# A change to a kernel

A Trainium2 kernel in raw Bass. Each change is traced through the code before it is run; then its result is given, and at the end why.

## The inputs

The reference program's inputs, by name, type and shape:

~~~text
x: float32 [2, 256, 256]
ctx_1024: float32 [2, 4096, 256]
mask_1x1xSxS2_if1: int32 [1, 1, 256, 4096]
mask_SxS2_ff0: float32 [256, 4096]
L0_xattn_Wq: float32 [256, 256]
L0_xattn_bq: float32 [256]
L0_xattn_Wk: float32 [256, 256]
L0_xattn_bk: float32 [256]
L0_xattn_Wv: float32 [256, 256]
L0_xattn_bv: float32 [256]
L0_xattn_Wo: float32 [256, 256]
L0_xattn_bo: float32 [256]
L0_attn_norm_w: float32 [256]
L0_attn_in_w: float32 [1024, 256]
L0_attn_in_b: float32 [1024]
L0_attn_dwa_k: float32 [512, 1, 4]
L0_attn_dwa_b: float32 [512]
L0_attn_A: float32 [512, 16]
L0_attn_Bm: float32 [16, 512]
L0_attn_sym_k: float32 [512, 1, 9]
L0_attn_sym_b: float32 [512]
L0_attn_pw_w: float32 [512, 512]
L0_attn_pw_b: float32 [512]
L0_attn_ha_w: float32 [256, 512]
L0_attn_ha_b: float32 [256]
L0_attn_hb_w: float32 [256, 512]
L0_attn_hb_b: float32 [256]
L0_attn_fuse_w: float32 [512, 512]
L0_attn_fuse_b: float32 [512]
L0_attn_out_w: float32 [256, 512]
L0_attn_out_b: float32 [256]
L0_ffn_ln1_g: float32 [256]
L0_ffn_ln1_b: float32 [256]
L0_ffn_w1: float32 [1024, 256]
L0_ffn_b1: float32 [1024]
L0_ffn_ln2_g: float32 [1024]
L0_ffn_ln2_b: float32 [1024]
L0_ffn_w2: float32 [256, 1024]
L0_ffn_b2: float32 [256]
L1_xattn_Wq: float32 [256, 256]
L1_xattn_bq: float32 [256]
L1_xattn_Wk: float32 [256, 256]
L1_xattn_bk: float32 [256]
L1_xattn_Wv: float32 [256, 256]
L1_xattn_bv: float32 [256]
L1_attn_Wq: float32 [256, 1024]
L1_attn_Wk: float32 [256, 1024]
L1_attn_Wv: float32 [256, 1024]
L1_attn_Wo: float32 [1024, 256]
L1_ffn_expert_embeddings: float32 [8, 256]
L1_ffn_first_linear: float32 [8, 512, 256]
L1_ffn_second_linear: float32 [8, 256, 512]
~~~

## The kernel

This version passes the check below. Parts that the changes do not touch are left out, as marked.

~~~python
import itertools
from contextlib import ExitStack
import numpy as np
import concourse.bass as bass
from concourse import mybir
F32 = mybir.dt.float32
BF16 = mybir.dt.bfloat16
I32 = mybir.dt.int32
ALU = mybir.AluOpType
ACT = mybir.ActivationFunctionType
AX = mybir.AxisListType
P = 128
B, S, S2, D = 2, 256, 4096, 256
T = B * S
TT = T // P
CT = D // P
H, DH = 16, 16
G = 4
# ... lines 19 to 21 left out
CH = 512
NCH = S2 // CH
ROWS = 6 * DH
KROWS = ROWS + 3
# ... lines 26 to 28 left out
Q_PARTS = (0, 1, 2, 0, 1, 0)
# ... lines 30 to 41 left out
COLS = {"bq": 2, "bk": 2, "in_b": 8, "dwa_b": 4, "sym_b": 4, "pw_b": 4, "ha_b": 2, "hb_b": 2,
        "fuse_b": 4, "norm_w": 2, "dwa_k": 16, "sym_k": 36, "bq1": 2, "bk1": 2}
ROW_NAMES = {"bo": 256, "out_b": 256, "g1": 256, "b1": 256, "w1b": 1024, "g2": 1024, "b2": 1024,
             "w2b": 256, "bv": 256, "bv1": 256}
GROUPS = B * (H // 4)
QUARTERS = 4
# ... lines 48 to 56 stand in the diff
    for name, n in sizes.items():
        out[name] = at
        at += n
    return out, at
COL_AT, N_COLS = offsets(COLS)
ROW_AT, N_ROWS = offsets(ROW_NAMES)
CONST_AT, N_CONSTS = offsets(CONSTS)
N_FFN_ROWS = ROW_AT["bv"]
def ring_slots():
    turn = itertools.count()
    keys, values, exps, tops, contexts = {}, {}, {}, {}, {}
    for c in range(NCH + LAG):
        for i in range(2):
            if c < NCH:
                keys[0, c, i] = next(turn)
            if c >= LAG:
                values[0, c - LAG, i] = next(turn)
    for pair in range(2):
        tops[0, pair] = next(turn)
    for gg in range(GROUPS):
# ... lines 77 to 101 left out
def build(nc, t):
    ctx = ExitStack()
    with ctx:
        arena = ctx.enter_context(nc.sbuf_tensor("arena", [P, 53120], F32))
        psum = ctx.enter_context(nc.psum_tensor("psum", [P, 8, 512], F32))
        def sem(name):
            return ctx.enter_context(nc.semaphore(name))
        def f32(at, n):
            return arena[:, at:at + n]
        def b16(at, n):
            return arena[:, at:at + n // 2].bitcast(BF16)
        KST = [b16(8192 * i, 16384).rearrange("p (j n) -> p j n", j=G) for i in range(2)]
        CTX = [f32(16384 + 1024 * i, 1024).rearrange("p (c n) -> p c n", c=CT) for i in range(SLOTS)]
        K32 = [f32(22528 + 512 * i, 512) for i in range(3)]
# ... lines 116 to 118 left out
        MASKB = b16(33296, 8192).rearrange("p (t n) -> p t n", t=2)
        QST = b16(37392, 8192).rearrange("p (h n) -> p h n", h=H)
        PR = [f32(41488 + 1024 * i, 1024) for i in range(4)]
        KPT = [b16(45584 + 768 * i, 1536).rearrange("p (r n) -> p r n", r=3) for i in range(3)]
        CTXS = f32(47888, 256)
        X = f32(48144, 1024).rearrange("p (t c) -> p t c", t=TT)
        PVS = f32(49168, 256)
        CTXN = f32(49424, 1024).rearrange("p (t c) -> p t c", t=TT)
        at = 50448
        IDENT = f32(at, 128); at += 128
        IDENTB = b16(at, 128); at += 64
        COLT = f32(at, N_COLS); at += N_COLS
        BV = f32(at, 256); at += 256
        MX = [f32(at + 32 * i, 32) for i in range(2)]; at += 64
        ONESB2 = b16(at, 2); at += 1
        M8 = f32(at, 8); at += 8
        MR = f32(at, 8); at += 8
        MPART = b16(at, 24).rearrange("p (m r) -> p m r", r=3); at += 12
        RINV = f32(at, 8).rearrange("p (t j) -> p t j", t=2); at += 8
        BN = f32(at, 48); at += 48
# ... lines 139 to 150 stand in the diff
        WV = f32(52608, 512).rearrange("p (c f) -> p c f", c=CT)
        def col(name, i):
            return COLT[:, COL_AT[name] + i:COL_AT[name] + i + 1]
# ... lines 154 to 191 left out
        UH = f32(26624, 4096).rearrange("p (t f) -> p t f", t=TT)
# ... lines 193 to 215 left out
        PM = [f32(at, 512).rearrange("p (t n) -> p t n", t=2) for at in (40960, 41472, 46096, 46608)]
# ... lines 217 to 243 left out
        at = 52096
# ... lines 245 to 252 left out
        ESUM = f32(at, 4); at += 4
# ... lines 254 to 256 left out
        FSUM = f32(at, 64); at += 64
# ... lines 258 to 264 left out
        kparts = nc.dram_tensor("kparts", [B, 3, D, S2], BF16, kind="Internal").ap()
        qparts = nc.dram_tensor("qparts", [3, D, T], BF16, kind="Internal").ap()
# ... lines 267 to 276 stand in the diff
        ln_var = sem("ln_var")
        ln_sd = sem("ln_sd")
        h_ready = sem("h_ready")
        ht_psum = sem("ht_psum")
# ... lines 281 to 287 stand in the diff
        k_split = sem("k_split")
        k_low = sem("k_low")
        k_stored = [sem(f"k_stored{i}") for i in range(3)]
        k_stacked = [[sem(f"k_stacked{i}_{q}") for q in range(QUARTERS)] for i in range(2)]
        ring_filled = sem("ring_filled")
        ring_drained = sem("ring_drained")
        s_ready = sem("s_ready")
        s_maxed = sem("s_maxed")
        m_step = sem("m_step")
        pv_done = sem("pv_done")
        pv_copied = sem("pv_copied")
# ... lines 299 to 305 stand in the diff
            b_out x_ready
            c_padded c_in c_in_copied c_a_weights c_conv_b c_sigmoid c_silu c_a c_a_copied
# ... lines 308 to 317 left out
        on = {name: sem(name) for name in SIGNALS}
        def by_part_of(ap):
# ... lines 320 to 326 stand in the diff
            return t["ctxT"][b].rearrange("(c p) n -> p c n", p=P)[:, :, c * CH:(c + 1) * CH]
        @block.sync
# ... lines 329 to 346 stand in the diff
                b, g = gg // GPB, gg % GPB
# ... lines 348 to 396 stand in the diff
                first_values_done(c + 2)
                load_ctx(1, c, 0)
            for gg in range(GROUPS - 2):
# ... lines 400 to 417 left out
            def load(dst, src, name):
                sp.dma_start(dst, src).then_inc(on[name], 16)
# ... lines 420 to 428 left out
            load(WO, by_part("woT"), "rows_loaded")
            load(WOUT, by_part("woutT"), "rows_loaded")
            load(ROWS_T, t["rows"][:, 0:N_FFN_ROWS].broadcast_to((P, N_FFN_ROWS)), "rows_loaded")
            sp.wait_ge(on["w_quantised"], 6)
            for dst, name in ((WHA, "whaT"), (WHB, "whbT"), (WFU, "wfuT")):
                load(dst, by_part(name), "mix_loaded")
# ... lines 435 to 441 stand in the diff
            sp.wait_ge(on["c_habm"], 1)
            load(CONST, t["consts"], "const_loaded")
            sp.wait_ge(on["c_fuse"], 4)
            load(CTXK[0], t["ctx"][0].rearrange("(k p) c -> p k c", p=P), "ctxk_loaded0")
            sp.wait_ge(on["c_out"], 4)
            def load_mask(n):
                unit, half = n // 2, n % 2
# ... lines 449 to 476 left out
            sp.dma_start(t["out"].rearrange("(t p) c -> p t c", p=P), X).then_inc(out_stored, 16)
            sp.wait_ge(out_stored, 16)
        @block.gpsimd
        def _(pool):
            nc.gpsimd.memset(IDENT, 0.0).then_inc(built, 1)
            nc.gpsimd.memset(IDENTB, 0.0).then_inc(built, 1)
            nc.gpsimd.memset(ONES, 1.0).then_inc(built, 1)
            nc.gpsimd.memset(ONESB2, 1.0).then_inc(built, 1)
            pool.wait_ge(built, 4)
            for m in (IDENT, IDENTB):
                nc.gpsimd.affine_select(out=m, in_=m, compare_op=ALU.not_equal, fill=1.0, base=0,
# ... lines 488 to 497 stand in the diff
            pool.wait_ge(on["c_padded"], 2)
            nc.gpsimd.memset(AWK, 0.0).then_inc(on["c_a_weights"], 1)
            nc.gpsimd.memset(ABIAS, 0.0).then_inc(on["c_a_weights"], 1)
            pool.wait_ge(on["c_a_weights"], 2)
            pool.wait_ge(on["bm_loaded"], 48)
# ... lines 503 to 509 left out
            for piece in range(16):
                pool.wait_ge(on["f_rope_part"], 3 * (piece + 1))
                i, half = piece % 8 // 2, piece % 2
# ... lines 513 to 520 left out
        def _(act):
            def load_ctx(c):
                act.dma_start(CTX[c], ctx_chunk(0, c)).then_inc(ctx_loaded[c], 16)
            def load_mask(i):
# ... lines 525 to 544 stand in the diff
                if r >= 3:
                    act.wait_ge(k_stored[r % 3], 16 * (r // 3))
                bias = COLT[:, COL_AT["bk"] + f:COL_AT["bk"] + f + 1]
                nc.scalar.activation(KPT[r % 3][:, 0, :], ring_bank(slot), ACT.Identity, bias=bias).then_inc(k_copied, 1)
                nc.scalar.activation(K32[r % 3], ring_bank(slot), ACT.Identity, bias=bias).then_inc(ring_drained, 1)
            def copy_values(b, c, i):
                slot, kc = VALUE_AT[b, c, i], 4 * c + 2 * i
                act.wait_ge(ring_filled, slot + 1)
                nc.scalar.activation(V[:, kc:kc + 2, :, 0:DH],
                                     ring_bank(slot).rearrange("p (o h d) -> p o h d", o=2, h=H),
                                     ACT.Copy).then_inc(ring_drained, 1)
            def copy_tops(gg):
                for pair in range(2):
                    slot, b, j = TOP_AT[gg, pair], gg // GPB, G * (gg % GPB) + 2 * pair
                    act.wait_ge(ring_filled, slot + 1)
                    nc.scalar.activation(QST[ROWS:KROWS, j:j + 2, b * S:(b + 1) * S],
                                         ring_heads(slot)[ROWS:KROWS], ACT.Copy).then_inc(ring_drained, 1)
            def exps(step):
                for pair in range(2):
                    slot = EXP_AT[step, pair]
                    act.wait_ge(ring_filled, slot + 1)
                    if pair == 0 and step >= 4:
                        act.wait_ge(pv_done, step - 3)
                    nc.scalar.activation(PR[step % 4][:, pair * CH:(pair + 1) * CH], ring_bank(slot), ACT.Exp)\
                      .then_inc(ring_drained, 1)
            def copy_weighed(gg):
# ... lines 571 to 573 left out
                nc.scalar.activation(PVS, PV, ACT.Copy).then_inc(pv_copied, 1)
            def copy_context(gg):
                slot = CONTEXT_AT[gg]
                act.wait_ge(ring_filled, slot + 1)
# ... lines 578 to 590 stand in the diff
                    if m == KC // 2 - 1 and gg + 1 < GROUPS:
                        copy_tops(gg + 1)
# ... lines 593 to 605 left out
            def root():
                sqrts[0] += 1
                act.wait_ge(ln_var, sqrts[0])
                nc.scalar.activation(SD[:, 0:4], SD[:, 4:8], ACT.Sqrt).then_inc(ln_sd, 1)
            turns = [1]
            def copy_turned(dst, scale=None):
                for c in range(CT):
                    act.wait_ge(ht_psum, CT * turns[0] + c + 1)
                    if scale is None:
                        nc.scalar.activation(dst[:, c, :], psum[:, 6 + c, :], ACT.Copy).then_inc(ht_ready, 1)
                    else:
                        nc.scalar.activation(dst[:, c, :], psum[:, 6 + c, :], ACT.Identity,
                                             scale=col(scale, c)).then_inc(ht_ready, 1)
# ... lines 619 to 670 left out
            for n in range(8):
                act.wait_ge(on["d_hidden"], n + 1)
                part = UH[:, n // 2, n % 2 * 512:(n % 2 + 1) * 512]
# ... lines 674 to 694 left out
            for w in range(4):
                act.wait_ge(on["e_bias"], w + 1)
                signal(nc.scalar.activation(PE1[w % 2], PE1[w % 2], ACT.Exp, bias=ENB[:, w:w + 1],
                                            accum_out=ESUM[:, w:w + 1]), "e_exp")
# ... lines 699 to 711 left out
            def head_exps(n):
# ... lines 713 to 716 left out
                for qt in range(2):
                    seen = keys(n, qt)
                    signal(nc.scalar.activation(PM[n % 4][:, qt, 0:seen], src[:, qt, 0:seen], ACT.Exp, scale=DM ** -0.5,
                                                bias=FNB[:, 2 * n + qt:2 * n + qt + 1],
                                                accum_out=FSUM[:, 2 * n + qt:2 * n + qt + 1]), "f_exp")
# ... lines 722 to 751 left out
        def _(dve):
            dve.wait_ge(x_loaded, 16)
            for i in range(TT):
                nc.vector.bn_stats(BN[:, 6 * i:6 * i + 6], X[:, i, :]).then_inc(ln_step, 1)
# ... lines 756 to 760 left out
            nc.vector.tensor_scalar(SD[:, 4:8], mean[:, :, 1], 1e-5, None, ALU.add).then_inc(ln_var, 1)
            dve.wait_ge(ln_sd, 1)
            nc.vector.reciprocal(SD[:, 4:8], SD[:, 0:4]).then_inc(ln_step, 1)
            dve.wait_ge(ln_step, 2 * TT + 1)
# ... lines 765 to 792 stand in the diff
                if half == 0:
                    dve.wait_ge(mask_loaded[qt], 32)
                at = slice(half * 2 * CH, (half + 1) * 2 * CH)
                nc.vector.tensor_scalar(MASKB[:, qt, at], MASKI[:, qt, at], 0.0, MASKED, ALU.is_equal, ALU.mult)\
                  .then_inc(mask_step, 1)
            def row_tops(n):
                g, i = divmod(n, UNITS)
                col = QUARTERS * (i % 8) + i // 8
                dve.wait_ge(s_ready, n + 1)
                nc.vector.tensor_reduce(MX[g % 2][:, col:col + 1], unit_banks(n).rearrange("p b n -> p (b n)"),
                                        AX.X, ALU.max).then_inc(s_maxed, 1)
            def split_max(g):
                n = 5 * g
                dve.wait_ge(s_maxed, UNITS * (g + 1))
# ... lines 807 to 813 left out
                nc.vector.scalar_tensor_tensor(out=MR, in0=M8, scalar=-1.0, in1=MPART[:, :, 0],
                                               op0=ALU.mult, op1=ALU.subtract).then_inc(m_step, 1)
                dve.wait_ge(m_step, n + 3)
                nc.vector.tensor_copy(MPART[:, :, 1], MR).then_inc(m_step, 1)
                dve.wait_ge(m_step, n + 4)
                nc.vector.tensor_tensor(MPART[:, :, 2], MR, MPART[:, :, 1], ALU.subtract).then_inc(m_step, 1)
# ... lines 820 to 825 stand in the diff
                dve.wait_ge(norm_step, n + 1)
                out = CTXN[:, 2 * b:2 * b + 2, G * DH * g:G * DH * (g + 1)].rearrange("p t (j d) -> p t j d", j=G)
                nc.vector.tensor_tensor(out, turned[:, :, :, 0:DH],
                                        RINV.unsqueeze(3).broadcast_to((P, 2, G, DH)), ALU.mult)\
                  .then_inc(norm_step, 1)
                dve.wait_ge(norm_step, n + 2)
                flat = CTXN[:, 2 * b:2 * b + 2, G * DH * g:G * DH * (g + 1)]
                bv = BV[:, G * DH * g:G * DH * (g + 1)].unsqueeze(1).broadcast_to((P, 2, G * DH))
                nc.vector.tensor_tensor(flat, flat, bv, ALU.add).then_inc(norm_step, 1)
# ... lines 835 to 840 left out
            def quantise_weights():
                dve.wait_ge(on["raw_loaded"], 32)
# ... lines 843 to 851 left out
                for n, (w, tw) in enumerate(((W1RAW, TW1), (W2RAW, TW2))):
# ... lines 853 to 855 left out
                    dve.wait_ge(signal, 3 * n + 1)
                    nc.vector.tensor_scalar(w, w, ROUND, 1.0, ALU.subtract, ALU.min).then_inc(signal, 1)
# ... lines 858 to 873 stand in the diff
                for i in range(2):
                    if c < NCH:
# ... lines 876 to 878 left out
                    for _ in range(UNITS_AT[c] // 2 - (c < NCH)):
                        row_tops(n)
                        if n == UNITS - 1:
                            split_max(0)
                        n += 1
            for step in range(GROUPS * KC):
                n = step + UNITS + AHEAD
                if n < GROUPS * UNITS:
                    row_tops(n)
                    if n % UNITS == UNITS - 1:
                        split_max(n // UNITS)
                gg, k = divmod(step, KC)
                if k == 5 and gg:
                    normalise(gg - 1)
                if k % 2 == 1 and step >= 3:
                    before = divmod(step // 2 - 1, KC // 2)
# ... lines 895 to 900 left out
            def root():
                roots[0] += 1
                dve.wait_ge(ln_sd, roots[0])
                mark(nc.vector.reciprocal(SD[:, 4:8], SD[:, 0:4]))
                done()
            def deviation(factor=1.0, eps=1e-5):
# ... lines 907 to 910 left out
                ins.then_inc(ln_var, 1)
# ... lines 912 to 933 left out
            for i in range(TT):
                centred(HS, X, i).then_inc(h_ready, 1)
            dve.wait_ge(h_ready, 2 * TT)
# ... lines 937 to 993 left out
            dve.wait_ge(on["rows_loaded"], 48)
# ... lines 995 to 1009 left out
            for n in range(8):
                i, half = n // 2, n % 2
# ... lines 1012 to 1043 left out
            for i in range(TT):
                centred(HLE, X, i).then_inc(h_ready, 1)
# ... lines 1046 to 1048 left out
            def mask_scores(w):
                for n in range(8):
                    half = n // 4
                    if n % 4 == 0:
                        dve.wait_ge(on[f"mask1_loaded{half}"], 16 * (w + 1))
# ... lines 1054 to 1066 left out
                nc.vector.tensor_tensor(ENB[:, one], CQ[:, one], ET[:, one], ALU.subtract).then_inc(on["e_bias"], 1)
# ... lines 1068 to 1088 left out
            for i in range(TT):
                centred(HLE, X, i).then_inc(h_ready, 1)
# ... lines 1091 to 1093 left out
            for piece in range(16):
                which, i, half = piece // 8, piece % 8 // 2, piece % 2
# ... lines 1096 to 1104 left out
                part = on["f_rope_part"]
                nc.vector.tensor_tensor(T2[piece % 2][:, :, 0:DM // 2], src[:, :, DM // 2:DM], lo, ALU.mult)\
                  .then_inc(part, 1)
                nc.vector.tensor_tensor(T2[piece % 2][:, :, DM // 2:DM], src[:, :, 0:DM // 2], hi, ALU.mult)\
                  .then_inc(part, 1)
                nc.vector.tensor_tensor(out, src, c, ALU.mult).then_inc(part, 1)
# ... lines 1111 to 1128 left out
            def scale_exps(n):
# ... lines 1130 to 1132 left out
                for qt in range(2):
                    part = PM[n % 4][:, qt, 0:keys(n, qt)]
# ... lines 1135 to 1156 left out
            for i in range(TT):
                centred(HLE, X, i).then_inc(h_ready, 1)
# ... lines 1159 to 1181 left out
            nc.vector.tensor_tensor(gap, best2, best1, ALU.subtract).then_inc(on["g_logits"], 1)
# ... lines 1183 to 1208 left out
            for i in range(TT):
                dve.wait_ge(on["g_sel"], i + 1)
                nc.vector.tensor_tensor(SELW[:, i], SEL[:, i],
                                        weights[:, i, :].unsqueeze(2).broadcast_to((P, E, CAP)), ALU.mult)\
# ... lines 1213 to 1215 left out
                nc.vector.tensor_copy(SELT[:, k, :], psum[:, [0, 1, 0, 1][k], :]).then_inc(on["g_selt_copied"], 1)
            for i in range(TT):
                dve.wait_ge(on["g_out"], i + 1)
# ... lines 1219 to 1239 stand in the diff
            def project_keys(b, c, f):
                slot, n = KEY_AT[b, c, f], load_number(b, c, 0)
                pe.wait_ge(ctx_loaded[n % SLOTS], 16 * (n // SLOTS + 1))
                ring_free(slot)
                for k in range(CT):
                    last = nc.tensor.matmul(ring_bank(slot), WK[:, k, f * P:(f + 1) * P], CTX[n % SLOTS][:, k, :],
                                            start=(k == 0), stop=(k == CT - 1))
                last.then_inc(ring_filled, 1)
            def project_values(b, c, i):
                slot, n = VALUE_AT[b, c, i], load_number(b, c, b)
                pe.wait_ge(ctx_loaded[n % SLOTS], 16 * (n // SLOTS + 1))
# ... lines 1251 to 1257 left out
            def scores(n, masked):
                g, i = divmod(n, UNITS)
                quarter, j, qt, b = i // 8, i % 8 // 2, i % 2, g // GPB
                if n >= 2:
                    pe.wait_ge(s_maxed, n - 1)
                if i % 8 == 0:
                    pe.wait_ge(k_stacked[g % 2][quarter], 96 * (g // 2 + 1))
                q = QST[0:ROWS, G * (g % GPB) + j, b * S + qt * P:b * S + (qt + 1) * P]
                for half in range(2):
                    at = slice((2 * quarter + half) * CH, (2 * quarter + half + 1) * CH)
                    out = unit_banks(n)[:, half, :]
                    last = nc.tensor.matmul(out, q, KST[g % 2][0:ROWS, j, at], start=True, stop=not masked,
                                            skip_group_check=True)
                    if masked:
                        last = nc.tensor.matmul(out, IDENTB, MASKB[:, qt, at], start=False, stop=True,
                                                skip_group_check=True)
                last.then_inc(s_ready, 1)
# ... lines 1275 to 1284 left out
            def turned_scores(step, masked):
                gg, kc = divmod(step, KC)
                b, g = divmod(gg, GPB)
                if kc == 0:
                    pe.wait_ge(ring_drained, TOP_AT[gg, 1] + 1)
                    pe.wait_ge(kones_loaded[gg % 2], 16)
# ... lines 1291 to 1305 left out
            def weigh_values(step):
# ... lines 1307 to 1309 left out
                pe.wait_ge(ring_drained, EXP_AT[step, 1] + 1)
# ... lines 1311 to 1316 left out
            def turn_context(gg):
# ... lines 1318 to 1320 left out
                for qt in range(2):
                    last = nc.tensor.transpose(ring_bank(slot)[:, qt * P:(qt + 1) * P], PVS[:, qt * P:(qt + 1) * P],
                                               IDENT)
                last.then_inc(ring_filled, 1)
# ... lines 1325 to 1331 stand in the diff
                            scores(n, masked)
                            n += 1
                        project_values(0, c - LAG, i)
                        for _ in range(UNITS_AT[c] // 2 - (c < NCH)):
                            scores(n, masked)
                            n += 1
                turn_max(0)
                for gg in range(GROUPS):
                    for m in range(KC // 2):
                        if m == KC // 2 - 1 and gg + 1 < GROUPS:
                            turn_max(gg + 1)
                        for step in (KC * gg + 2 * m, KC * gg + 2 * m + 1):
                            turned_scores(step, masked)
                            if step + UNITS + AHEAD < GROUPS * UNITS:
                                scores(step + UNITS + AHEAD, masked)
                        if keys_at(gg, m):
                            project_keys(1, *keys_at(gg, m))
                        if gg and m == 1:
                            turn_context(gg - 1)
                        if gg or m:
# ... lines 1352 to 1355 left out
                        if gg + 1 == GROUPS and m == KC // 4:
                            pe.wait_ge(on["w_summed"], 2)
                            pe.wait_ge(s_maxed, GROUPS * UNITS)
                            nc.tensor.matmul(psum[:, 0, 0:2], ONES, WSUM, start=True, stop=True)\
                              .then_inc(on["w_total"], 1)
# ... lines 1361 to 1380 stand in the diff
                attend(True)
            with pe.Else():
                attend(False)
            turns = [1]
            def turn(src, need, sem_=None):
                pe.wait_ge(ht_ready, CT * turns[0])
                for c in range(CT):
# ... lines 1388 to 1392 left out
                    last.then_inc(ht_psum, 1)
                turns[0] += 1
            def turned():
                pe.wait_ge(ht_ready, CT * turns[0])
# ... lines 1397 to 1413 left out
            pe.wait_ge(on["rows_loaded"], 48)
# ... lines 1415 to 1421 left out
            pe.wait_ge(on["mix_loaded"], 80)
            pe.wait_ge(on["bm_loaded"], 48)
# ... lines 1424 to 1490 left out
            for n in range(8):
                i, half = n // 2, n % 2
# ... lines 1493 to 1503 left out
            for i in range(TT):
                pe.wait_ge(on["d_turned2_copied"], i + 1)
# ... lines 1506 to 1512 stand in the diff
                linear(psum[:, f, :], WQ1, hs, f, "e_q")
            pe.wait_ge(on["e_q_copied"], CT)
# ... lines 1515 to 1557 left out
            for w in range(4):
                if w < 3:
# ... lines 1560 to 1566 stand in the diff
            turn(AO, 0)
            turned()
            for i in range(TT):
                linear_rows(psum[:, i, 0:256], tok(HTE, i), WV1, True, "e_out")
            turn(HLE, 3 * TT, h_ready)
            turned()
            pe.wait_ge(on["qkv_loaded"], 64)
            def project(which, first_wait):
                for n in range(8):
                    i, half = n // 2, n % 2
# ... lines 1577 to 1697 left out
            for k in range(4):
                pe.wait_ge(on["g_selt_copied"], 4)
                for m in range(IT):
                    for e in (2 * k, 2 * k + 1):
                        half = e % 2
# ... lines 1703 to 1726 left out
def layout(inputs):
# ... lines 1728 to 1735 left out
    rows = {"bo": a["L0_xattn_bo"], "out_b": a["L0_attn_out_b"], "g1": a["L0_ffn_ln1_g"],
# ... lines 1737 to 1768 left out
~~~

## The check

Each version is built for the chip and then run in the instruction-level simulator with its race detector on. The run must end, and the outputs must be finite and agree with the reference within bounds. A version can fail by a data race, a semaphore race, a deadlock, NaN or inf, wrong values, a read of memory that it has not written, or a refusal by the build. The simulator fills memory that was never written with NaN and refuses most reads of bytes that still belong to an earlier tile. The race detector takes semaphore waits and drains, with what follows from them, as order. Queue order serves between TensorE's matmuls and transposes, except in the row-tile case below; on another engine it does not order a compute instruction's write after an earlier compute instruction's read, whatever the distance. It also counts as data races, when nothing orders them, two engines on one PSUM bank and 32-partition quadrant, reads included; two matmuls from different row tiles of one tiling mode into one bank and quadrant; and two Pool instructions in which different Q7 cores both read or both write the same 16 partitions, the cores being counted from each operand's start partition. A wait on an engine's compute instruction covers its earlier compute instructions. Most reads of SBUF or PSUM bytes last written under another tensor's name are refused, padding included.

## Change 1, to the kernel above

~~~diff
--- before.py
+++ after.py
@@ -48,9 +48,10 @@
 UNITS = 8 * QUARTERS
 RING = 3
 SLOTS = 6
-LAG = 4
+LAG = 3
+BRANCH = 4
 AHEAD = 6
-UNITS_AT = {5: 6, 6: 6, 7: 6, 8: 6, 9: 4, 10: 4, 11: 6}
+UNITS_AT = {4: 4, 5: 4, 6: 4, 7: 4, 8: 4, 9: 4, 10: 8}
 CONSTS = {"upper": P, "slots": CAP, "experts": E, "cos": 2 * DM, "sin": 2 * DM, "causal": 2 * S}
 def offsets(sizes):
     at, out = 0, {}
@@ -139,12 +140,15 @@
         MV = f32(at, 8); at += 8
         SD = f32(at, 8); at += 8
         FLAGF = f32(at, 4); at += 4
+        MSUM = f32(at, 8); at += 8
+        TABLES = f32(at, 2); at += 2
         FLAG = arena[0:1, at:at + 1].bitcast(I32); at += 1
         ONES = f32(at, 128); at += 128
         AW = f32(at, IT * DS).rearrange("p (t s) -> p t s", t=IT); at += IT * DS
         assert at <= 52096, at
         MASKI = arena[:, 8192:8192 + 8192].bitcast(I32).rearrange("p (t n) -> p t n", t=2)
         HN = f32(41488, 1024).rearrange("p (t c) -> p t c", t=TT)
+        UNREAD = [b16(43536 + 512 * i, 1024) for i in range(4)]
         HT = f32(42512, 1024).rearrange("p (c n) -> p c n", c=CT)
         WQ = f32(37392, 512).rearrange("p (c f) -> p c f", c=CT)
         WK = f32(52096, 512).rearrange("p (c f) -> p c f", c=CT)
@@ -267,10 +271,13 @@
         x_loaded = sem("x_loaded")
         cols_loaded = sem("cols_loaded")
         wq_loaded = sem("wq_loaded")
-        wkv_loaded = sem("wkv_loaded")
+        wk_loaded = sem("wk_loaded")
+        wv_loaded = sem("wv_loaded")
+        bv_loaded = sem("bv_loaded")
         mask_loaded = [sem(f"mask_loaded{i}") for i in range(2)]
         built = sem("built")
         kones_loaded = [sem(f"kones_loaded{i}") for i in range(2)]
+        mask_summed = sem("mask_summed")
         mask_counted = sem("mask_counted")
         mask_step = sem("mask_step")
         ln_step = sem("ln_step")
@@ -281,7 +288,6 @@
         ht_ready = sem("ht_ready")
         q_psum = sem("q_psum")
         q_split = sem("q_split")
-        q_ready = sem("q_ready")
         q_stacked = sem("q_stacked")
         ctx_loaded = [sem(f"ctx_loaded{i}") for i in range(SLOTS)]
         k_copied = sem("k_copied")
@@ -299,7 +305,7 @@
         norm_step = sem("norm_step")
         out_stored = sem("out_stored")
         SIGNALS = """
-            bm_loaded raw_loaded mix_loaded rows_loaded  bv1_loaded l1w_loaded
+            bm_loaded raw_loaded mix_loaded rows_loaded  l1w_loaded
             ctxt_loaded0 ctxt_loaded1 ctxk_loaded0 ctxk_loaded1 mask1_loaded0 mask1_loaded1
             qkv_loaded const_loaded emb_loaded w1e_loaded w2e_loaded
             w_summed w_total w_quantised
@@ -320,7 +326,9 @@
             return ap.rearrange("(c p) n -> p c n", p=P)
         block = ctx.enter_context(nc.Block())
         def piece_number(b, c, f):
-            return 2 + 2 * NCH * b + 2 * c + f
+            return f if b + c == 0 else CT + 2 * NCH * b + 2 * c + f
+        def query_piece(f):
+            return CT + f
         def load_number(b, c, again):
             return c + NCH * (b + again)
         def ctx_chunk(b, c):
@@ -329,18 +337,14 @@
         def _(sp):
             sp.dma_start(X, t["x"].rearrange("(t p) c -> p t c", p=P)).then_inc(x_loaded, 16)
             sp.dma_start(COLT, t["cols"]).then_inc(cols_loaded, 16)
+            sp.dma_start(WK, t["wkT"].rearrange("(c p) f -> p c f", p=P)).then_inc(wk_loaded, 16)
             sp.dma_start(WQ, t["wqT"].rearrange("(c p) f -> p c f", p=P)).then_inc(wq_loaded, 16)
-            sp.dma_start(WK, t["wkT"].rearrange("(c p) f -> p c f", p=P)).then_inc(wkv_loaded, 16)
-            sp.dma_start(WV, t["wvT"].rearrange("(c p) f -> p c f", p=P)).then_inc(wkv_loaded, 16)
-            sp.dma_start(arena[ROWS:KROWS, 0:8192], t["ones"]).then_inc(kones_loaded[0], 16)
-            sp.dma_start(BV, t["rows"][:, ROW_AT["bv"]:ROW_AT["bv"] + 256].broadcast_to((P, 256)))\
-              .then_inc(cols_loaded, 16)
-            sp.dma_start(AW, t["A"].rearrange("(t p) s -> p t s", p=P)).then_inc(on["bm_loaded"], 16)
+            sp.dma_start(WV, t["wvT"].rearrange("(c p) f -> p c f", p=P)).then_inc(wv_loaded, 16)
             def stored(r):
                 sp.wait_ge(k_stored[r % 3], 16 * (r // 3 + 1))
             def store_k(b, c, f):
                 r = piece_number(b, c, f)
-                sp.wait_ge(k_low, r - 1)
+                sp.wait_ge(k_low, r + 1)
                 sp.dma_start(kparts[b, :, f * P:(f + 1) * P, c * CH:(c + 1) * CH].rearrange("r p n -> p r n"),
                              KPT[r % 3]).then_inc(k_stored[r % 3], 16)
             def load_stack(gg, quarter):
@@ -348,49 +352,55 @@
                 at = slice(quarter * 2 * CH, (quarter + 1) * 2 * CH)
                 for r in range(6):
                     src = kparts[b, K_PARTS[r], g * G * DH:(g + 1) * G * DH, at]
-                    sp.dma_start(KST[gg % 2][DH * r:DH * (r + 1), :, at],
+                    sp.dma_start(KST[gg % 2][r:ROWS:6, :, at],
                                  src.rearrange("(j d) n -> d j n", d=DH)).then_inc(k_stacked[gg % 2][quarter], 16)
             def load_ctx(b, c, again):
                 n = load_number(b, c, again)
                 sp.dma_start(CTX[n % SLOTS], ctx_chunk(b, c)).then_inc(ctx_loaded[n % SLOTS], 16)
             def first_values_done(c):
                 sp.wait_ge(ring_drained, VALUE_AT[0, c, 1] + 1)
+            def three_stored(last):
+                for r in range(3):
+                    stored(last - r)
             for f in range(CT):
-                sp.wait_ge(q_ready, f + 1)
-                sp.dma_start(qparts[:, f * P:(f + 1) * P, :].rearrange("r p n -> p r n"), KPT[f])\
-                  .then_inc(k_stored[f], 16)
+                store_k(0, 0, f)
+            sp.dma_start(arena[ROWS:KROWS, 0:8192], t["ones"]).then_inc(kones_loaded[0], 16)
             for f in range(CT):
-                stored(f)
-            for r in range(6):
-                sp.dma_start(QST[DH * r:DH * (r + 1), :, :],
-                             qparts[Q_PARTS[r]].rearrange("(h d) n -> d h n", d=DH)).then_inc(q_stacked, 16)
-            for c in range(NCH):
+                r = query_piece(f)
+                sp.wait_ge(k_low, r + 1)
+                sp.dma_start(qparts[:, f * P:(f + 1) * P, :].rearrange("r p n -> p r n"), KPT[r % 3])\
+                  .then_inc(k_stored[r % 3], 16)
+            for c in range(1, NCH):
                 for f in range(CT):
                     store_k(0, c, f)
+                if c == 1:
+                    for f in range(CT):
+                        stored(query_piece(f))
+                    for r in range(6):
+                        sp.dma_start(QST[r:ROWS:6, :, :], qparts[Q_PARTS[r]].rearrange("(h d) n -> d h n", d=DH))\
+                          .then_inc(q_stacked, 16)
                 if c == 2:
-                    for r in range(3):
-                        stored(piece_number(0, 1, 1) - r)
+                    three_stored(piece_number(0, 1, 1))
                     load_stack(0, 0)
+                    sp.dma_start(BV, t["rows"][:, ROW_AT["bv"]:ROW_AT["bv"] + 256].broadcast_to((P, 256)))\
+                      .then_inc(bv_loaded, 16)
+                    sp.dma_start(AW, t["A"].rearrange("(t p) s -> p t s", p=P)).then_inc(on["bm_loaded"], 16)
                 if c == 3:
+                    sp.wait_ge(mask_step, 8)
+                    sp.dma_start(arena[ROWS:KROWS, 8192:16384], t["ones"]).then_inc(kones_loaded[1], 16)
                     first_values_done(0)
                     load_ctx(0, 6, 0)
                 if c == 4:
-                    for r in range(3):
-                        stored(piece_number(0, 3, 1) - r)
+                    three_stored(piece_number(0, 3, 1))
                     load_stack(0, 1)
-                    sp.wait_ge(mask_step, 8)
-                    sp.dma_start(arena[ROWS:KROWS, 8192:16384], t["ones"]).then_inc(kones_loaded[1], 16)
                     first_values_done(1)
                     load_ctx(0, 7, 0)
-                if c == 5:
-                    load_stack(1, 0)
                 if c == 6:
-                    for r in range(3):
-                        stored(piece_number(0, 5, 1) - r)
+                    three_stored(piece_number(0, 5, 1))
                     load_stack(0, 2)
-            for r in range(3):
-                stored(piece_number(0, 7, 1) - r)
+            three_stored(piece_number(0, 7, 1))
             load_stack(0, 3)
+            load_stack(1, 0)
             for quarter in range(1, QUARTERS):
                 load_stack(1, quarter)
             for c in range(SLOTS):
@@ -435,7 +445,7 @@
             sp.wait_ge(pv_done, 8 * KC)
             load(CTXT[0], by_part_of(t["ctxT"][0]), "ctxt_loaded0")
             sp.wait_ge(norm_step, 3 * NG)
-            load(BV, t["rows"][:, ROW_AT["bv1"]:ROW_AT["bv1"] + 256].broadcast_to((P, 256)), "bv1_loaded")
+            load(BV, t["rows"][:, ROW_AT["bv1"]:ROW_AT["bv1"] + 256].broadcast_to((P, 256)), "l1w_loaded")
             load(WQ1, by_part("wq1T"), "l1w_loaded")
             load(WK1, by_part("wk1"), "l1w_loaded")
             load(WV1, by_part("wv1T"), "l1w_loaded")
@@ -488,10 +498,16 @@
                                         pattern=[[-1, P]], channel_multiplier=1).then_inc(built, 1)
             nc.gpsimd.memset(V[:, :, :, DH:VW], 1.0).then_inc(built, 1)
             nc.gpsimd.memset(V_flat[:, KC * H * VW:KC * H * VW + 16], 0.0).then_inc(built, 1)
+            def low_part(r):
+                at = r % 3
+                nc.gpsimd.tensor_tensor(KPT[at][:, 2, :], K32[at], KPT[at][:, 1, :], ALU.subtract).then_inc(k_low, 1)
             for idx in range(4 * NCH):
                 pool.wait_ge(k_split, 2 * (idx + 1))
-                at = (idx + 2) % 3
-                nc.gpsimd.tensor_tensor(KPT[at][:, 2, :], K32[at], KPT[at][:, 1, :], ALU.subtract).then_inc(k_low, 1)
+                low_part(idx if idx < CT else idx + CT)
+                if idx == CT - 1:
+                    for f in range(CT):
+                        pool.wait_ge(q_split, 4 * (f + 1))
+                        low_part(query_piece(f))
             pool.wait_ge(pv_done, NG * KC)
             nc.gpsimd.memset(VAL[:, :, :, 0:4], 0.0).then_inc(on["c_padded"], 1)
             nc.gpsimd.memset(VAL[:, :, :, S + 4:PAD], 0.0).then_inc(on["c_padded"], 1)
@@ -525,20 +541,27 @@
                 qt, half = i // 2, i % 2
                 at = slice(half * 2048, (half + 1) * 2048)
                 act.dma_start(MASKI[:, qt, at], t["mask"][qt * P:(qt + 1) * P, at]).then_inc(mask_loaded[qt], 16)
-            load_ctx(0)
-            load_ctx(1)
+            for c in range(3):
+                load_ctx(c)
             load_mask(0)
             load_mask(1)
-            load_ctx(2)
+            act.wait_ge(built, 3)
+            nc.scalar.activation(TABLES[:, 0:1], ONES[:, 0:1], ACT.Sqrt)
+            act.wait_ge(ln_var, 1)
+            nc.scalar.activation(SD[:, 0:4], SD[:, 4:8], ACT.Sqrt).then_inc(ln_sd, 1)
+            load_ctx(3)
             load_mask(2)
             load_mask(3)
-            for c in range(3, SLOTS):
+            for c in range(4, SLOTS):
                 load_ctx(c)
-            act.wait_ge(ln_var, 1)
-            nc.scalar.activation(SD[:, 0:4], SD[:, 4:8], ACT.Sqrt).then_inc(ln_sd, 1)
-            for c in range(CT):
-                act.wait_ge(ht_psum, c + 1)
-                nc.scalar.activation(HT[:, c, :], psum[:, 2 + c, :], ACT.Copy).then_inc(ht_ready, 1)
+            def sum_mask(i):
+                qt, half = i // 4, i % 4
+                act.wait_ge(mask_step, i + 1)
+                if i >= 4:
+                    act.wait_ge(mask_summed, i - 3)
+                at = slice(half * 2 * CH, (half + 1) * 2 * CH)
+                nc.scalar.activation(UNREAD[i % 4], MASKB[:, qt, at], ACT.Copy, accum_out=MSUM[:, i:i + 1])\
+                  .then_inc(mask_summed, 1)
             def copy_keys(b, c, f):
                 slot, r = KEY_AT[b, c, f], piece_number(b, c, f)
                 act.wait_ge(ring_filled, slot + 1)
@@ -578,13 +601,20 @@
                 if gg:
                     act.wait_ge(norm_step, 3 * gg)
                 nc.scalar.activation(CTXS, ring_bank(slot)[:, 0:256], ACT.Copy).then_inc(ring_drained, 1)
-            act.wait_ge(cols_loaded, 32)
+            act.wait_ge(cols_loaded, 16)
             for c in range(NCH + LAG):
                 for i in range(2):
                     if c < NCH:
                         copy_keys(0, c, i)
                     if c >= LAG:
                         copy_values(0, c - LAG, i)
+                    if c == 2:
+                        for part in range(2 * i, 2 * i + 2):
+                            sum_mask(part)
+                    if c == 3:
+                        for part in range(4 + 2 * i, 6 + 2 * i):
+                            sum_mask(part)
+            nc.scalar.activation(TABLES[:, 1:2], ONES[:, 0:1], ACT.Exp)
             copy_tops(0)
             for gg in range(GROUPS):
                 for m in range(KC // 2):
@@ -765,28 +795,29 @@
             for i in range(TT):
                 nc.vector.tensor_scalar(HN[:, i, :], X[:, i, :], MV[:, 2 * i:2 * i + 1], SD[:, 4 + i:5 + i],
                                         ALU.subtract, ALU.mult).then_inc(h_ready, 1)
-            dve.wait_ge(cols_loaded, 32)
-            for f in range(CT):
-                n = 4 * f
+            for c in range(CT):
+                dve.wait_ge(ht_psum, c + 1)
+                nc.vector.tensor_copy(HT[:, c, :], psum[:, 2 + c, :]).then_inc(ht_ready, 1)
+            def split_queries(f):
+                n, at = 4 * f, query_piece(f) % 3
+                if query_piece(f) >= 3:
+                    dve.wait_ge(k_stored[at], 16)
                 dve.wait_ge(q_psum, f + 1)
-                nc.vector.tensor_scalar(K32[f], psum[:, f, :], COLT[:, COL_AT["bq"] + f:COL_AT["bq"] + f + 1],
+                nc.vector.tensor_scalar(K32[at], psum[:, f, :], COLT[:, COL_AT["bq"] + f:COL_AT["bq"] + f + 1],
                                         DH ** -0.5, ALU.add, ALU.mult).then_inc(q_split, 1)
                 dve.wait_ge(q_split, n + 1)
-                nc.vector.tensor_copy(KPT[f][:, 0, :], K32[f]).then_inc(q_split, 1)
+                nc.vector.tensor_copy(KPT[at][:, 0, :], K32[at]).then_inc(q_split, 1)
                 dve.wait_ge(q_split, n + 2)
-                nc.vector.tensor_tensor(K32[f], K32[f], KPT[f][:, 0, :], ALU.subtract).then_inc(q_split, 1)
+                nc.vector.tensor_tensor(K32[at], K32[at], KPT[at][:, 0, :], ALU.subtract).then_inc(q_split, 1)
                 dve.wait_ge(q_split, n + 3)
-                nc.vector.tensor_copy(KPT[f][:, 1, :], K32[f]).then_inc(q_split, 1)
-                dve.wait_ge(q_split, n + 4)
-                nc.vector.tensor_tensor(KPT[f][:, 2, :], K32[f], KPT[f][:, 1, :], ALU.subtract)\
-                  .then_inc(q_ready, 1)
+                nc.vector.tensor_copy(KPT[at][:, 1, :], K32[at]).then_inc(q_split, 1)
             def split_keys(b, c, f):
-                r = piece_number(b, c, f)
-                at = r % 3
-                dve.wait_ge(k_copied, r - 1)
+                at = piece_number(b, c, f) % 3
+                idx = 2 * NCH * b + 2 * c + f
+                dve.wait_ge(k_copied, idx + 1)
                 dve.wait_ge(ring_drained, KEY_AT[b, c, f] + 1)
                 nc.vector.tensor_tensor(K32[at], K32[at], KPT[at][:, 0, :], ALU.subtract).then_inc(k_split, 1)
-                dve.wait_ge(k_split, 2 * (r - 2) + 1)
+                dve.wait_ge(k_split, 2 * idx + 1)
                 nc.vector.tensor_copy(KPT[at][:, 1, :], K32[at]).then_inc(k_split, 1)
             def mask_part(i):
                 qt, half = i // 4, i % 4
@@ -820,6 +851,8 @@
             def normalise(gg):
                 b, g = gg // GPB, gg % GPB
                 n = 3 * gg
+                if gg == 0:
+                    dve.wait_ge(bv_loaded, 16)
                 dve.wait_ge(ring_drained, CONTEXT_AT[gg] + 1)
                 turned = CTXS.rearrange("p (t j e) -> p t j e", t=2, j=G)
                 nc.vector.reciprocal(RINV, turned[:, :, :, DH]).then_inc(norm_step, 1)
@@ -858,16 +891,20 @@
                     dve.wait_ge(signal, 3 * n + 2)
                     nc.vector.tensor_scalar(flat, w, -1.0, None, ALU.max).then_inc(signal, 1)
             n = 0
+            dve.wait_ge(cols_loaded, 16)
             for c in range(NCH + LAG):
-                if c < LAG + 1:
+                if c < BRANCH:
                     for i in range(2):
                         split_keys(0, c, i)
+                    if c == 0:
+                        for f in range(CT):
+                            split_queries(f)
                     if c in (1, 2):
                         for i in range(4):
                             mask_part(4 * (c - 1) + i)
-                    if c == LAG:
+                    if c == BRANCH - 1:
                         dve.wait_ge(mask_counted, 1)
-                        nc.vector.tensor_reduce(FLAGF[0:1, 0:1], psum[0:1, 3, :], AX.X, ALU.min).then_inc(mask_step, 1)
+                        nc.vector.tensor_reduce(FLAGF[0:1, 0:1], psum[0:1, 3, 0:8], AX.X, ALU.min).then_inc(mask_step, 1)
                         dve.wait_ge(mask_step, 9)
                         nc.vector.tensor_scalar(FLAG, FLAGF[0:1, 0:1], 0.0, None, ALU.is_lt).then_inc(mask_step, 1)
                     continue
@@ -1219,21 +1256,6 @@
                 x_ready(nc.vector.tensor_tensor(X[:, i, :], X[:, i, :], psum[:, 4 + i, 0:256], ALU.add))
         @block.tensor
         def _(pe):
-            pe.wait_ge(built, 6)
-            for c in range(CT):
-                for i in range(TT):
-                    pe.wait_ge(h_ready, i + 1)
-                    last = nc.tensor.transpose(psum[:, 2 + c, i * P:(i + 1) * P], HN[:, i, c * P:(c + 1) * P],
-                                               IDENT)
-                last.then_inc(ht_psum, 1)
-            pe.wait_ge(wq_loaded, 16)
-            pe.wait_ge(ht_ready, CT)
-            for f in range(CT):
-                for c in range(CT):
-                    last = nc.tensor.matmul(psum[:, f, :], WQ[:, c, f * P:(f + 1) * P], HT[:, c, :],
-                                            start=(c == 0), stop=(c == CT - 1))
-                last.then_inc(q_psum, 1)
-            pe.wait_ge(wkv_loaded, 32)
             def ring_free(slot):
                 if slot >= RING:
                     pe.wait_ge(ring_drained, slot + 1 - RING)
@@ -1325,7 +1347,7 @@
             def attend(masked):
                 pe.wait_ge(q_stacked, 96)
                 n = 0
-                for c in range(LAG + 1, NCH + LAG):
+                for c in range(BRANCH, NCH + LAG):
                     for i in range(2):
                         if c < NCH:
                             project_keys(0, c, i)
@@ -1361,20 +1383,32 @@
                 weigh_values(GROUPS * KC - 2)
                 weigh_values(GROUPS * KC - 1)
                 turn_context(GROUPS - 1)
-            for c in range(LAG + 1):
+            pe.wait_ge(wk_loaded, 16)
+            for f in range(CT):
+                project_keys(0, 0, f)
+            pe.wait_ge(built, 6)
+            for c in range(CT):
+                for i in range(TT):
+                    pe.wait_ge(h_ready, i + 1)
+                    last = nc.tensor.transpose(psum[:, 2 + c, i * P:(i + 1) * P], HN[:, i, c * P:(c + 1) * P],
+                                               IDENT)
+                last.then_inc(ht_psum, 1)
+            pe.wait_ge(wq_loaded, 16)
+            pe.wait_ge(ht_ready, CT)
+            for f in range(CT):
+                for c in range(CT):
+                    last = nc.tensor.matmul(psum[:, f, :], WQ[:, c, f * P:(f + 1) * P], HT[:, c, :],
+                                            start=(c == 0), stop=(c == CT - 1))
+                last.then_inc(q_psum, 1)
+            pe.wait_ge(wv_loaded, 16)
+            for c in range(1, BRANCH):
                 for i in range(2):
                     project_keys(0, c, i)
                     if c >= LAG:
                         project_values(0, c - LAG, i)
-                if c == LAG - 1:
-                    pe.wait_ge(mask_step, 8)
-                    pe.wait_ge(built, 8)
-                    for qt in range(2):
-                        for n in range(NCH):
-                            last = nc.tensor.matmul(psum[0:1, 3, :], ONESB2[:, 0:1],
-                                                    MASKB[:, qt, n * CH:(n + 1) * CH],
-                                                    start=(qt + n == 0), stop=(qt == 1 and n == NCH - 1))
-                    last.then_inc(mask_counted, 1)
+            pe.wait_ge(built, 8)
+            pe.wait_ge(mask_summed, 8)
+            nc.tensor.matmul(psum[:, 3, 0:8], ONES, MSUM, start=True, stop=True).then_inc(mask_counted, 1)
             pe.wait_ge(mask_step, 10)
             any_masked = pe.value_load(FLAG, min_val=0, max_val=1)
             with pe.If(any_masked == 1):
@@ -1506,7 +1540,7 @@
                 linear_rows(psum[:, i, 0:256], tok(QHT, i), TW2, False, "d_down")
             turn(HLE, 2 * TT, h_ready)
             turned()
-            pe.wait_ge(on["l1w_loaded"], 48)
+            pe.wait_ge(on["l1w_loaded"], 64)
             pe.wait_ge(on["x_ready"], 3 * TT)
             hs = [HTE[:, c, :] for c in range(CT)]
             for f in range(CT):
@@ -1560,7 +1594,6 @@
                     key_scores(w + 1)
                 turn_exps(w)
                 weigh_context(w)
-            pe.wait_ge(on["bv1_loaded"], 16)
             pe.wait_ge(on["e_masked"], 32)
             bias_rows([psum[:, i, 0:256] for i in range(TT)], BV[0:1, :])
             pe.wait_ge(on["e_normed"], 4)
~~~

### Trace

1. The hunks, in order:
   - Constants: LAG 4 to 3, BRANCH = 4 new, UNITS_AT rewritten. UNITS = 8 * QUARTERS and AHEAD = 6 are untouched.
   - SBUF: MSUM (8 columns), TABLES (2), and UNREAD, four 512-word pieces from 43536.
   - Semaphores: wk_loaded, wv_loaded, bv_loaded and mask_summed are new. wkv_loaded, q_ready and bv1_loaded go.
   - piece_number and query_piece renumber the KPT/K32 pieces.
   - SP: loads reordered, store threshold r + 1, KST and QST rows interleaved with step 6, BV and AW later, kones_loaded[1] earlier, load_stack(1, 0) last.
   - Later BV load: now counted on l1w_loaded, with PE waiting for 64.
   - Pool: low_part also serves the queries.
   - ACT: early Sqrt, sum_mask, Exp warm-up, cols_loaded 16.
   - DVE: copies HT, split_queries on KPT[2] and KPT[0], branch at BRANCH, flag from psum[0:1, 3, 0:8].
   - PE: first key projections before the transposes, the flag matmul, attend from BRANCH.

2. Piece numbering. Pieces are keys 0, 1, then queries 2, 3, then keys 4, 5 for c = 1, up to 2 + 14 + 1 = 17 for c = 7. Slots r % 3 run 0, 1, 2, 0, 1, 2.
   - Does query piece 3 overwrite piece 0 in KPT[0]? "if query_piece(f) >= 3: dve.wait_ge(k_stored[at], 16)" waits for the store of piece 0.
   - Key piece 4 waits in copy_keys for k_stored[1] at 16, piece 1's store.
   - Piece 5 waits for k_stored[2] at 16, query 2's store.
   - Piece 6 waits for k_stored[0] at 32, after pieces 0 and 3.
   
   Each slot has one store in flight, and the reuse is ordered.

3. Pool and SP counts. Pool order is low_part(0), (1), then (2), (3) after q_split 4 and 8, then idx + 2 from idx 2. So k_low reaches r + 1 exactly when piece r is done, which is what store_k and the query stores await. split_keys uses idx, with k_copied at idx + 1; k_copied counts keys only. These agree.

4. Interleaved rows. r:ROWS:6 gives 16 partitions (for r = 0: 0, 6 to 90), equal to DH. KST and QST use the same r and d placement, so the contraction over 96 rows pairs the same products. This is a DMA side with one partition dim, not a compute operand.

5. Mask flag. sum_mask waits for mask_step i + 1 and writes MSUM[:, i:i+1]; PE waits for mask_summed 8 and multiplies by ONES. Does bank 3 still hold transposes someone reads? PE already waited for ht_ready at CT, which follows DVE's copies from banks 2 and 3. A masked entry makes its sum negative, so the minimum of eight columns tests below zero correctly. UNREAD covers 43536 to 45584, which is PR[2] and PR[3]; their first exps wait for ring fills that PE issues after mask_summed, so the WAW is ordered. "act.wait_ge(built, 3)" covers the third memset, ONES.

6. Prefix liveness. PE fills key slots 0 and 1, then needs h_ready from DVE, which needs ln_sd from ACT, which ACT gives before its first copy_keys. DVE copies HT before split_keys. mask_part runs at c = 1 and 2; ACT asks for parts 0 to 3 at c = 2 and 4 to 7 at c = 3. PE's flag matmul follows c = 3, when DVE waits for mask_counted after its c = 3 split_keys. No cycle is found here. SP's mask_step wait at c = 3 is met from c = 2.

7. Score units before the main loop. How many does attend issue for c = 4 to 10? Per i, one printed "scores(n, masked)" precedes project_values, then "UNITS_AT[c] // 2 - (c < NCH)" more; the subtraction accounts for the one in the c < NCH branch. So each c issues UNITS_AT[c].
   - Old table: 6 + 6 + 6 + 6 + 4 + 4 + 6 = 38 = UNITS + AHEAD.
   - New table: 4 × 6 + 8 = 32, with AHEAD still 6.
   
   The last unit issued in the prefix is n = 31.

8. DVE side. Its loop uses the same table and does split_max(0) at n = UNITS - 1 = 31. So it makes 32 row_tops, s_maxed reaches 32, and split_max(0) passes. Lines 876 to 878 are left out, but the same "- (c < NCH)" marks one unit there.

9. First step of the main loop. On PE, turn_max(0), then step 0: turned_scores(0), then "scores(step + UNITS + AHEAD, masked)" is scores(38). Its local n is not used again, so units 32 to 37 are issued by nobody. scores(38) has n >= 2 and does "pe.wait_ge(s_maxed, n - 1)", a wait for 37. i = 38 - 32 = 6, so no stack wait intervenes.

10. Can s_maxed reach 37? Its only printed increment is in row_tops. DVE at step 0 has n = 0 + 32 + 6 = 38 and runs row_tops(38), which first does "dve.wait_ge(s_ready, n + 1)", a wait for 39. s_ready increments once per scores call and stands at 32. PE waits for s_maxed 37 (value 32), DVE for s_ready 39 (value 32). Neither can move, in either arm of the If, since both call attend with the same counts. Even with n = 38 issued, s_ready would be only 33.

11. Remaining places. BV is awaited through bv_loaded in normalise(0). The second BV load adds 16 to l1w_loaded, making 64, and PE waits for 64 before the layer. WV has its own wait before value projections. The WK wait precedes the first key projection. The ring order follows LAG in ring_slots, whose rest is partly left out.

12. Weighing. The prefix orders its new buffers by printed waits; no race was found there. The count of 32 against a continuation at 38 stops PE and DVE on every schedule at the first main-loop step, before any output is stored. A hang is forecast.

Verdict before the run: it deadlocks (chance of passing: 4 in 100).

### Result

The version deadlocked.

~~~text
DeadlockException: Deadlock detected!
simulate(): machine quiescent with 53 timeline(s) still parked — deadlock:
  core 0 I-10468: parked on SemWait { wait: SyncWait { sync_type: semaphore, id: 146, ant_name: Some("s_maxed"), wait_mode: sem_ge_imm, wait_value: Some(37), wait_reg: None }, receive_overhead_ns: 29 }
  core 0 I-183: parked on SemWait { wait: SyncWait { sync_type: semaphore, id: 131, ant_name: Some("k_low"), wait_mode: sem_ge_imm, wait_value: Some(19), wait_reg: None }, receive_overhead_ns: 0 }
  core 0 I-2879: parked on SemWait { wait: SyncWait { sync_type: semaphore, id: 145, ant_name: Some("s_ready"), wait_mode: sem_ge_imm, wait_value: Some(39), wait_reg: None }, receive_overhead_ns: 7 }
~~~

## Trying a fix

Steps 7 to 10 found this: s_maxed 37 is PE's wait in scores(38), s_ready 39 is DVE's in row_tops(38). UNITS_AT must total UNITS + AHEAD = 38. AHEAD = 0 would starve turn_max(gg + 1), so the missing six go to c = 10.

~~~diff
--- before.py
+++ after.py
@@ -52,5 +52,5 @@
 BRANCH = 4
 AHEAD = 6
-UNITS_AT = {4: 4, 5: 4, 6: 4, 7: 4, 8: 4, 9: 4, 10: 8}
+UNITS_AT = {4: 4, 5: 4, 6: 4, 7: 4, 8: 4, 9: 4, 10: 14}
 CONSTS = {"upper": P, "slots": CAP, "experts": E, "cos": 2 * DM, "sin": 2 * DM, "causal": 2 * S}
 def offsets(sizes):
~~~

The table now sums to 24 + 14 = 38, so units 32 to 37 precede scores(38) on PE and DVE alike. Each half of c = 10 issues seven units; split_max(0) still falls at n = 31. Unit 32 waits for load_stack(1, 0), which SP issues after load_stack(0, 3) without waiting for later PE work. The remaining risk is a fault in the later layers that the hang hid, such as the merged l1w_loaded count; it looks small. Chance of passing: 88 in 100.

The patched version passed the check.

The pass confirms that units 32 to 37 were the missing work and that the prefix and later layers satisfy this check; the patched version was not run on a chip. The patch cures the fault, with no wait added. It gives up the change's last entry: c = 10 carries 14 units, not 8. Earlier entries could likely share the six, untested. That AHEAD = 0 starves turn_max(gg + 1) rests on left-out lines.

## Why change 1 failed

The deciding rule is that a wait passes only when its count is reached; it comes from the printed waits and the message. Before the change, the entries of `UNITS_AT` added up to the index at which both main loops continue, and that sum alone protected these lines. On a chip the same waits would never be met: the Trainium skill's page on debugging hangs lists unsatisfiable semaphore waits as a cause. Not run.

The trace in hindsight. Steps 7, 9 and 10 decided it, and they hold. Step 1's "load_stack(1, 0) last" is loose, since `load_stack(1, quarter)` for quarters 1 to 3 still follows it. Step 8 leaned on the left-out part of DVE's loop, and DVE's parked wait agrees with its count. Step 5 took `MASKED` to be negative from a left-out line. Step 11 left part of `ring_slots` open. The passing result settles, for this check, the doubts in steps 2 to 6 about slot reuse, the interleaved stacks, the mask flag's waits and the prefix, since the patched version changes only the last entry of `UNITS_AT`.

To carry over. When a change to a prologue table alters how many units are issued ahead, sum the table and compare it with the index at which the main loop continues, on the producing and the consuming engine alike.
